# A change to a kernel

A Trainium2 kernel in raw Bass. Each change is traced through the code before it is run; then its result is given, and at the end why.

## The inputs

The reference program's inputs, by name, type and shape:

~~~text
L0_attn_hidden_states: float32 [4, 512, 256]
L0_attn_Wq: float32 [256, 256]
L0_attn_bq: float32 [256]
L0_attn_Wk: float32 [256, 64]
L0_attn_bk: float32 [64]
L0_attn_Wv: float32 [256, 64]
L0_attn_bv: float32 [64]
L0_attn_Wo: float32 [256, 256]
L0_attn_bo: float32 [256]
L0_ffn_ln_w: float32 [256]
L0_ffn_ff_ln_w: float32 [256]
L0_ffn_wq: float32 [256, 2048]
L0_ffn_wk: float32 [256, 512]
L0_ffn_wv: float32 [256, 512]
L0_ffn_wo: float32 [2048, 256]
L0_ffn_wg: float32 [256, 16]
L0_ffn_w1: float32 [16, 256, 256]
L0_ffn_w3: float32 [16, 256, 256]
L0_ffn_w2: float32 [16, 256, 256]
L1_attn_q_kernel: float32 [256, 2048]
L1_attn_k_kernel: float32 [256, 512]
L1_attn_v_kernel: float32 [256, 512]
L1_attn_out_kernel: float32 [2048, 256]
L1_ffn_in_gamma: float32 [256]
L1_ffn_in_beta: float32 [256]
L1_ffn_agg_w: float32 [256, 256]
L1_ffn_agg_b: float32 [256]
L1_ffn_pn_gamma: float32 [256]
L1_ffn_pn_beta: float32 [256]
L1_ffn_d1_w: float32 [256, 1024]
L1_ffn_d1_b: float32 [1024]
L1_ffn_d2_w: float32 [1024, 256]
L1_ffn_d2_b: float32 [256]
L1_ffn_bc_w: float32 [256, 256]
L1_ffn_bc_b: float32 [256]
L1_ffn_gate_w: float32 [256, 256]
L1_ffn_gate_b: float32 [256]
L1_ffn_out_gamma: float32 [256]
L1_ffn_out_beta: float32 [256]
~~~

## The kernel

This version passes the check below. Parts that the changes do not touch are left out, as marked.

~~~python
import itertools
import numpy as np
import concourse.bass as bass
from concourse import mybir
from contextlib import ExitStack
P = 128
B, S, D = 4, 512, 256
T = S // P
NT = B * T
KC = D // P
E, TOPK, H = 16, 4, 256
HC = H // P
KV = 4
# ... lines 14 to 18 left out
QW = 512
KW = 128
# ... lines 21 to 43 left out
        self.sem, self.n = sem, 0
    def up(self, by=1):
        self.n += by
        return (self, self.n)
# ... lines 48 to 52 left out
    def wait_ge(self, *values):
        flat, most = list(values), {}
        while flat:
            v = flat.pop()
            if isinstance(v, list):
                flat.extend(v)
            elif v is not None and v[1] > max(self.met.get(v[0], 0), most.get(v[0], 0)):
                most[v[0]] = v[1]
        for count, value in most.items():
            self.eng.wait_ge(count.sem, value)
            self.met[count] = value
class Own:
    def __init__(self, made):
        self.made, self.n = made, 0
    def turn(self):
        self.n += 1
        return (self.made, self.n - 1)
# ... lines 70 to 73 left out
        self.before, self.full, self.free = (bank.empty, bank.uses - 1), (bank.filled, bank.uses), (bank.empty, bank.uses)
# ... lines 75 to 80 left out
    def take(self):
        self.n += 1
        return Use(self.banks[(self.n - 1) % len(self.banks)])
class Slot:
    def __init__(self, ap, after):
        self.ap, self.after, self.users = ap, after, []
class Ring:
    def __init__(self, aps):
        self.slots, self.n = [Slot(a, []) for a in aps], 0
    def take(self):
        i = self.n % len(self.slots)
        self.slots[i] = Slot(self.slots[i].ap, self.slots[i].users)
        self.n += 1
        return self.slots[i]
class Step:
    def __init__(self, kind, of=None):
        self.kind, self.of = kind, of
# ... lines 98 to 103 left out
def cols(c0, n):
    return slice(c0, c0 + n)
class Plan:
    def __init__(self, nc, io, out, ctx):
        self.nc, self.io, self.out, self.ctx = nc, io, out, ctx
        self.order = []
        self.scalar_made, self.vector_made, self.pool_made = (self.count(n) for n in ("scalar_made", "vector_made", "pool_made"))
        banks = [ctx.enter_context(nc.psum_tensor(f"bank{i}", [P, BANK], F32)) for i in range(8)]
# ... lines 112 to 114 left out
        self.ident = top("ident", [P, P])
# ... lines 116 to 136 left out
        def sb(name, shape, dt=F32):
            return stack.enter_context(self.nc.sbuf_tensor(f"{prefix}_{name}", shape, dt, side=side))
        return sb
    def step(self, kind, of=None):
        s = Step(kind, of)
        self.order.append(s)
        return s
# ... lines 144 to 146 left out
        s.made = [self.pool_made.up() for _ in range(2)]
# ... lines 148 to 160 left out
        s.after = [(b.empty, b.uses) for b in self.banks]
# ... lines 162 to 169 left out
        s.count, s.after = self.stage_loaded[i], slot.after
        slot.loaded = s.count.up(16 * len(pieces))
        return slot
    def split(self, slot, width, hi, lo, after=None, view=lambda a: a):
        s = self.step("split")
        s.raw, s.hi, s.lo, s.loaded, s.after = view(slot.ap[:, 0:width]), hi, lo, slot.loaded, after
        s.hi_made, s.lo_made = self.scalar_made.up(), self.pool_made.up()
        slot.users.append(s.lo_made)
        return s.lo_made
    def norm_buffers(self, sb, name, parts=P, tiles=T):
# ... lines 180 to 187 left out
        s.norm, s.tiles, s.eps, s.ready, s.after = norm, tiles, eps, ready, norm.read
# ... lines 189 to 193 left out
    def feature_major(self, srcs, ready, ring, hi, lo, scale=None, scale_ready=None, after=None):
        made, turned = [], []
# ... lines 196 to 206 left out
    def attention(self, ph, wide, roomy, ahead):
        nc, io = self.nc, self.io
        stack = ExitStack()
        sb = self.allocator(stack, f"p{ph}", ("left", "right")[ph % 2])
        A = Phase()
        A.wide = wide
        A.hd = hd = 128 if wide else 64
        A.nk = nk = KW // hd
# ... lines 215 to 217 left out
        A.scale = 1.0 / float(np.sqrt(hd))
# ... lines 219 to 232 left out
        A.n_all = sb("n_tiles", [P, 4 * D])
# ... lines 234 to 236 left out
        A.w_hi, A.w_lo = (sb(f"w_{s}", [P, 2, KC * WQKV], F32R) for s in ("hi", "lo"))
        A.o_hi, A.o_lo = (sb(f"o_{s}", [P, 2, KV * D], F32R) for s in ("hi", "lo"))
        A.cs, A.sn = sb("cos", [P, T, hd]), sb("sin", [P, T, hd])
        A.lnw = sb("lnw", [P, KC])
        A.mask = sb("mask", [P, 2 * P if wide else S], BF16)
# ... lines 242 to 244 left out
        s.after, s.count = fence, self.count(f"p{ph}_const")
        s.cos, s.sin = (io["rope1_cos"], io["rope1_sin"]) if wide else (io["rope0_cos"], io["rope0_sin"])
        s.norm_w = None if wide else io["L0_ffn_ln_w"]
        A.const = s.count.up(32 if wide else 48)
        s.zeroed, A.masked = self.pool_made.up(), self.pool_made.up()
        if wide:
            A.masked = self.pool_made.up()
        w_ready, o_ready, w_used, o_used = {}, {}, {}, {}
# ... lines 253 to 260 left out
            self.fence()
        A.aT_hi, A.aT_lo = (sb(f"aT_{s}", [P, B, KC, S], F32R) for s in ("hi", "lo"))
        rope_a = Ring([sb(f"rope_a{i}", [P, QW + KW])[:, :] for i in range(2)])
        rope_b = Ring([sb(f"rope_b{i}", [P, QW + KW])[:, :] for i in range(1)])
        tm = Ring([sb(f"tm{i}", [P, QW + nk * P])[:, :] for i in range(2)])
        v_sb = Ring([sb(f"v{i}", [P, T, KW])[:, :, :] for i in range(3)])
        q_st = Ring([sb(f"q{i}", [P, 8, P], F32R)[:, :, :] for i in range(5)])
# ... lines 268 to 274 stand in the diff
        n_tile = Ring([A.n_all[:, i * D:(i + 1) * D] for i in range(4)])
        if wide:
            sring, tring, wring = (Banks(self.banks[i:j]) for i, j in ((0, 2), (2, 4), (4, 8)))
        else:
            sring, tring = Banks(self.banks[0:4]), Banks(self.banks[4:8])
            wring = tring
        aT_ready, r2_read = {}, [None]
# ... lines 282 to 309 left out
        def prepare(c, b, unit):
# ... lines 311 to 315 left out
            rotated = {}
# ... lines 317 to 321 left out
        def products_of(c, b, unit, t, rotated):
            s = self.step("q_product", A)
            s.c, s.b, s.t, s.use, s.ready = c, b, t, wring.take(), [aT_ready[b], w_ready[c]]
            qb = s.use
            yield
            s = self.step("q_rotate", A)
            s.c, s.b, s.t, s.qb, s.kb, s.ready = c, b, t, qb, wring.take(), [aT_ready[b], w_ready[c]]
# ... lines 329 to 350 stand in the diff
            s.use, s.q = wring.take(), q_st.take()
            s.hi_made = self.scalar_made.up()
            yield
            k = self.step("k_turn", A)
            k.t, k.tm, k.q, k.q_use, k.q_hi = t, s.tm, s.q, s.use, s.hi_made
            k.use, k.k, k.hi_made = wring.take(), unit.k, self.scalar_made.up()
            s.tm.users.append(k.use.full)
            yield
            lo = self.step("k_low", A)
# ... lines 360 to 385 left out
        def exponentials():
            for sc in waiting:
                s = self.step("exp", A)
                s.o, s.j, s.use, s.prob, s.max_made = sc.o, sc.j, sc.use, sc.prob, sc.max_made
                sc.o.exps.append(sc.use.free)
            waiting.clear()
        def normalise(o):
            s = self.step("normalise", A)
            s.o, s.exps = o, o.exps
            s.inverted = self.vector_made.up()
# ... lines 396 to 401 stand in the diff
            if kt == o.nkt - 1:
                for pr in o.probs:
                    pr.users.append(s.use.full)
            o.prT.append(s.prT)
# ... lines 406 to 428 stand in the diff
            s.i = o.b * T + o.t
            s.res_ready = self.res_ready[s.i]
            self.res_ready[s.i] = s.use.free
            if not wide and o.c == NU - 1:
                done.append(s.i)
                if o.t % 2 or o.b == B - 1 and o.t == 2:
                    routing.append(self.route(self.routed, list(done), wring, 0 if (o.b, o.t) == (B - 1, T - 1) else 3))
                    done.clear()
# ... lines 437 to 445 left out
        made = Phase()
# ... lines 447 to 449 left out
        prev = settled = full = None
        pend = []
        for n_u, (c, b) in enumerate(units):
            unit = made
# ... lines 454 to 473 left out
            if not wide and (c, b) == (NU - 1, 0):
                self.routed = self.router(ph, A.rows, A.n_all, [x.users for x in n_tile.slots] + [self.sorted_clear], self.sorted_clear)
            for t, g in steps:
                if (t, g) == steps[-1] and c == 0 and b + 2 < B:
                    next(normed[b + 2])
                cur = group(c, b, unit, t, g)
                nturn = prev.nkt if prev else 0
# ... lines 481 to 491 stand in the diff
                    project_out(settled)
                    settled = None
                beside()
                if not wide:
                    scores(cur, 2, 3)
                for kt in range(0, min(2, nturn)):
                    turn(prev, kt)
# ... lines 499 to 504 stand in the diff
                    weighed = None
                for kt in range(2, nturn):
                    turn(prev, kt)
                exponentials()
                if wide:
                    scores(cur, 3)
                    exponentials()
                beside()
                settled = weighed
                pend = pend + [prev] if prev else []
                full = None
                if prev and prev.g == nk - 1:
                    full, pend = pend, []
                if g == nk - 1:
                    unit.q[t].users.append(cur.scored)
                prev = cur
            unit.k.users.append(cur.scored)
            for _ in back:
# ... lines 523 to 534 stand in the diff
        s = self.step("blank", A)
        s.zeroed, A.blanked = self.pool_made.up(), self.vector_made.up()
        s.after = self.tables_made
        A.blank_count = self.count(f"p{ph}_blanked")
    def clear(self, A, e):
        s = self.step("clear", A)
        s.e, s.after = e, self.sorted_read
# ... lines 542 to 561 left out
        s.count, s.after, s.tables = self.count(f"p{ph}_lnw"), w_free, self.tables_made
# ... lines 563 to 569 left out
        R.free = w_free
# ... lines 571 to 579 left out
        s.tiles, s.ready, s.after = tiles, [self.res_ready[i] for i in tiles], R.read.norm
# ... lines 581 to 593 left out
        s.n, s.padded, s.after = n, padded, R.read.norm
# ... lines 595 to 601 left out
        s.slots, s.ready, s.use = slots, made, ring.take()
        turn = s.use
        yield
        s = self.step("route_turned", R)
        s.n, s.use, s.hT = n, turn, R.hT.take()
# ... lines 607 to 609 left out
        s.n, s.hT, s.ready, s.use = n, hT, turn.free, ring.take()
# ... lines 611 to 614 left out
        s.n, s.use, s.after = n, logits, R.read.small
# ... lines 616 to 622 left out
        s.n, s.ready, s.use = n, picked, ring.take()
# ... lines 624 to 626 left out
        s.n, s.use, s.counted, s.slots, s.exped, s.place = n, ranks, R.counted, slots, exped, R.place.take()
# ... lines 628 to 630 left out
        s.inverted, s.placed = self.vector_made.up(), self.vector_made.up()
        s.gated = [self.vector_made.up() for _ in tiles]
        R.counted, R.read.small = s.use.free, [s.placed, s.use.free]
        ready = [s.placed, s.gated]
        yield
        s = self.step("route_send", R)
        s.slots, s.place, s.ready, s.clear = slots, place, ready, R.clear
# ... lines 638 to 649 left out
        sb = self.allocator(stack, f"p{ph}", ("left", "right")[ph % 2])
        yield
        A = Phase()
        R = self.routed
        fence = self.fence()
        A.w = sb("w", [P, E, EW])
        A.jump = sb("jump", [P, TOPK * TOPK - 1])
        A.upto = sb("upto", [P, E, E])
        A.day = sb("day", [P, 2])
        A.start = sb("start", [P, 2, E])
        A.iota = sb("iota", [P, 2 + 2 * E + TOPK * TOPK - 1], I32)
# ... lines 661 to 666 left out
        A.gate = sb("gate", [P, LATER])
        A.pick = sb("pick", [P, E])
        A.over = sb("over", [P, E, TOPK * TOPK - 1])
        A.cnt, A.ov, A.end, A.beg, A.lo, A.inn, A.w1 = (sb(n, [P, E]) for n in ("cnt", "ov", "end", "beg", "lo", "inn", "w1"))
        A.cum = sb("cum", [P, E, E])
        A.three, A.sums, A.list = sb("three", [P, 3, E]), sb("sums", [P, 3]), sb("list", [P, 2])
        A.li = sb("li", [1, 2 * P], I32)
        A.which = sb("which", [P, LATER + 1, E], BF16)
        A.one = sb("one", [P, LATER + 1, E])
        A.xin = sb("xin", [P, NT, D])
        upring, turnring, yring = Banks(self.banks[0:2]), Banks(self.banks[2:6]), Banks(self.banks[6:8])
        A.w_count = [self.count(f"p{ph}_w{e}") for e in range(E)]
# ... lines 679 to 681 left out
        s.after = fence
        s.upto = [self.pool_made.up() for _ in range(2)]
        s.iotas = [self.pool_made.up() for _ in range(5)]
        A.tables = [self.vector_made.up() for _ in range(3)]
# ... lines 686 to 737 left out
        A.add_count, A.added = [self.count(f"p{ph}_add{i}") for i in range(2)], [list(R.all_saved), list(self.saved)]
# ... lines 739 to 781 left out
    def small_attention(self, ph, ahead):
        io = self.io
        stack = ExitStack()
        sb = self.allocator(stack, f"p{ph}", ("left", "right")[ph % 2])
        A = Phase()
# ... lines 787 to 789 left out
        A.w_hi, A.w_lo = (sb(f"w_{s}", [P, KC, WW], F32R) for s in ("hi", "lo"))
        A.b_raw, A.sign, A.fill = sb("b_raw", [2, QK]), sb("sign", [2, 1]), sb("fill", [2, S])
        A.b_hi, A.b_st, A.ones = sb("b_hi", [2, QK], F32R), sb("b_st", [2, QK], F32R), sb("ones", [2, S], F32R)
        A.bv, A.bo = sb("bv", [P, KD]), sb("bo", [P, D])
# ... lines 794 to 800 left out
        s.after, s.count = self.boundary, self.count(f"p{ph}_const")
# ... lines 802 to 808 left out
        for to, x in (by_group(0, D), by_group(D, KD), (lambda a: a[..., QK:WW], lambda a: a[..., QK:WW])):
# ... lines 810 to 812 left out
        s.parts = [(lambda a, f=to: f(a[:, :]), lambda a, f=x: f(a[:, :])) for to, x in (by_group(0, D), by_group(D, KD))]
# ... lines 814 to 819 left out
        A.q_st = [sb(f"q_st{i}", [P, SKV, S], F32R) for i in range(2)]
        A.k_st = [sb(f"k_st{i}", [P, SKV, S], F32R) for i in range(2)]
        v_aug = Ring([sb(f"v_aug{i}", [P, T, SKV, VR])[:, :, :, :] for i in range(2)])
        s = self.step("small_ones", A)
        s.after, s.ones, s.count = fence, ones, self.count(f"p{ph}_ones")
# ... lines 825 to 833 left out
        prT = Ring([sb(f"prT{i}", [P, S])[:, :] for i in range(12)])
# ... lines 835 to 837 left out
        oT_hi, oT_lo = (Ring([sb(f"oT_{s}{i}", [P, KC, S], F32R)[:, :, :] for i in range(1)]) for s in ("hi", "lo"))
        norms = [self.norm_buffers(sb, f"ln{b}") for b in range(B)]
        n_tile = Ring([sb(f"n_tile{i}", [P, D])[:, :] for i in range(4)])
        sring, tring = Banks(self.banks[0:3]), Banks(self.banks[3:6])
        oring, wring, first_ring = Banks(self.banks[6:7]), Banks(self.banks[7:8]), Banks(self.banks[3:6] + self.banks[7:8])
# ... lines 843 to 954 left out
        def attend(b, qt):
# ... lines 956 to 958 left out
            def value(kv, kt, exps, ob, half):
# ... lines 960 to 966 left out
                weighed = s.use.full if kt == T - 1 else self.values_weighed.up()
# ... lines 968 to 982 left out
            for g in range(2):
                kv = qt * 2 + g
                ob = []
                for kt in range(T):
                    exps = []
# ... lines 988 to 999 left out
        def tail(b):
            oh, ol = oT_hi.take(), oT_lo.take()
            otm = o_tm_of[b]
            o_ready, turned = [], None
# ... lines 1004 to 1052 left out
    def thought(self, ph, final, roomy, ahead):
# ... lines 1054 to 1090 left out
        wring, cring = Banks(self.banks[0:6]), Banks(self.banks[6:8])
# ... lines 1092 to 1106 left out
        def gates(b):
            layer_norm(norm, [b * T + t for t in range(T - 1)])
            yield
            hi, lo = uT_hi.take(), uT_lo.take()
# ... lines 1111 to 1246 left out
def tensor_program(pe, plan):
    w = Gate(pe)
    ident = plan.ident
    experts_at = {e: e * EW for e in range(E)}
    w.wait_ge(plan.constants_made)
    for s in plan.order:
# ... lines 1253 to 1255 left out
        elif s.kind == "feature":
            w.wait_ge(s.use.before)
# ... lines 1258 to 1261 left out
        elif s.kind in ("q_product", "q_rotate"):
# ... lines 1263 to 1266 left out
            w.wait_ge(use.before, *s.ready)
            for k in range(KC):
                hi, lo = A.aT_hi[:, s.b, k, tok], A.aT_lo[:, s.b, k, tok]
# ... lines 1270 to 1273 left out
        elif s.kind == "q_turn":
            w.wait_ge(s.use.before, s.ready)
# ... lines 1276 to 1278 left out
        elif s.kind == "k_turn":
            w.wait_ge(s.use.before)
# ... lines 1281 to 1283 left out
        elif s.kind == "scores":
# ... lines 1285 to 1288 left out
            w.wait_ge(*(h.use.before for h in s.heads), *s.ready)
# ... lines 1290 to 1295 left out
                        ins.then_inc(h.use.full[0].sem)
        elif s.kind == "turn":
            o = s.o
            w.wait_ge(s.use.before)
            for j in range(KV):
                w.wait_ge(o.norms[j])
                ins = pe.transpose(s.use.ap[:, j * P:(j + 1) * P], o.probs[j].ap[:, s.kt * P:(s.kt + 1) * P], ident[:, :])
# ... lines 1303 to 1308 stand in the diff
                    w.wait_ge(o.prT_made[kt], o.u.v_made[o.t])
                    ins = pe.matmul(s.use.ap[cols(o.g * A.hd, A.hd), :], o.u.v.ap[:, o.k0 + kt, cols(o.g * A.hd, A.hd)],
                                    o.prT[kt].ap, start=kt == 0, stop=kt == first.nkt - 1)
            ins.then_inc(s.use.full[0].sem)
        elif s.kind == "project_out":
            c = s.o.c
            ohi = A.o_hi[:, c % 2, :].rearrange("p (j n) -> p j n", j=KV)
            olo = A.o_lo[:, c % 2, :].rearrange("p (j n) -> p j n", j=KV)
            out = s.use.ap[:, 0:D]
            w.wait_ge(s.use.before, *s.ready)
            for j in range(KV):
                hi, lo = s.hi.ap[:, cols(j * P, P)], s.lo.ap[:, cols(j * P, P)]
# ... lines 1321 to 1324 left out
        elif s.kind == "small_product":
            part, out = cols(s.c0, s.width), s.use.ap[0:s.width, :]
            w.wait_ge(s.use.before, *s.ready)
# ... lines 1328 to 1334 left out
        elif s.kind == "small_values":
            tok, part, out = cols(s.t * P, P), cols(D + KD, KD), s.use.ap[:, s.t * KD:(s.t + 1) * KD]
            w.wait_ge(s.use.before)
# ... lines 1338 to 1343 left out
        elif s.kind == "maximum":
            w.wait_ge(s.use.before, *s.ready)
# ... lines 1346 to 1348 left out
        elif s.kind == "store_maxima":
            w.wait_ge(s.use.before, s.lo, s.hi)
# ... lines 1351 to 1353 left out
        elif s.kind == "attend":
            rows = cols(s.r * RT, ROWS + 2)
            w.wait_ge(s.use.before, s.ready)
            pe.matmul(s.use.ap, A.k_st[s.b % 2][rows, s.kv, cols(s.kt * P, P)], A.q_st[s.b % 2][rows, s.kv, :],
                      start=True, stop=True).then_inc(s.use.full[0].sem)
        elif s.kind == "value":
            w.wait_ge(s.use.before, A.zeroed, *s.v_ready)
# ... lines 1361 to 1441 left out
        elif s.kind == "list_spread":
            w.wait_ge(s.turned.before, s.counted[-1])
# ... lines 1444 to 1446 left out
            for i, use in enumerate(s.uses):
                w.wait_ge(use.before, s.whiched)
# ... lines 1449 to 1451 left out
        elif s.kind == "block_turn":
            o = s.o
            w.wait_ge(o.turned.before, o.loaded)
# ... lines 1455 to 1457 left out
        elif s.kind == "block_up":
            o, k = s.o, s.half
            at = experts_at[o.i]
            w.wait_ge(o.up.before, o.turned.free, s.w_ready)
# ... lines 1462 to 1469 left out
        elif s.kind == "block_aturn":
            o = s.o
            w.wait_ge(o.at.before, o.up.free)
# ... lines 1473 to 1475 left out
        elif s.kind == "block_down":
            o = s.o
            at = experts_at[o.i]
            w.wait_ge(o.down.before, o.at.free)
# ... lines 1480 to 1483 left out
def scalar_program(act, plan):
    w = Gate(act)
    made = plan.scalar_made.sem
    for s in plan.order:
# ... lines 1488 to 1490 left out
        elif s.kind == "split":
            w.wait_ge(s.loaded, s.after)
            act.activation(s.hi, s.raw, ACT.Copy).then_inc(made)
        elif s.kind == "feature":
            w.wait_ge(s.use.full, *s.after)
            act.activation(s.hi, s.use.ap, ACT.Copy, scale=s.scale).then_inc(made)
        elif s.kind == "normed":
            for t, i in enumerate(s.tiles):
# ... lines 1499 to 1506 stand in the diff
        elif s.kind == "k_turn":
            w.wait_ge(s.use.full, s.k.after)
            act.activation(s.k.ap[:, 0, 0:A.nk, cols(s.t * P, P)], s.use.ap[:, 0:A.nk * P].rearrange("p (g n) -> p g n", g=A.nk),
                           ACT.Copy, scale=A.scale).then_inc(made)
        elif s.kind == "exp":
            sm, j = s.o.sm.ap, s.j
            w.wait_ge(s.max_made, s.prob.after, s.o.sm.after)
            act.activation(s.prob.ap[:, 0:s.o.w], s.use.ap[:, 0:s.o.w], ACT.Exp, bias=sm[:, 0, j:j + 1], scale=-1.0,
                           accum_out=sm[:, 1, j:j + 1]).then_inc(s.use.free[0].sem)
# ... lines 1516 to 1524 stand in the diff
            for out, x in s.parts:
                act.activation(out(A.b_hi), x(A.b_raw), ACT.Copy).then_inc(made)
        elif s.kind == "small_parts":
            r = slice(0, s.width)
            w.wait_ge(s.use.full, s.pp.after)
            act.activation(s.pp.ap[r, 0, :], s.use.ap[r, :], ACT.Copy, scale=s.sc).then_inc(made)
        elif s.kind == "store_maxima":
            w.wait_ge(s.use.full, s.after)
            act.activation(A.nm_p[s.qt % 2][:, :], s.use.ap[0:16, :], ACT.Copy).then_inc(s.use.free[0].sem)
# ... lines 1534 to 1536 left out
        elif s.kind == "value" and s.o:
            w.wait_ge(s.use.full, s.o.after)
            act.activation(s.o.ap, s.use.ap, ACT.Copy).then_inc(s.use.free[0].sem)
        elif s.kind == "thought_columns":
            w.wait_ge(s.use.full, s.after)
            act.activation(A.tT[:, :, :], s.use.ap[:, 0:KC * B].rearrange("p (k b) -> p k b", k=KC),
                           ACT.Copy).then_inc(s.use.free[0].sem)
# ... lines 1544 to 1550 left out
        elif s.kind == "broadcast":
            w.wait_ge(s.use.full)
            act.activation(A.bcast[:, s.b, :], s.use.ap[:, 0:D], ACT.Copy).then_inc(s.use.free[0].sem)
# ... lines 1554 to 1559 left out
        elif s.kind == "route_turned":
            n = s.n * D
            w.wait_ge(s.use.full, s.hT.after)
            act.activation(s.hT.ap[:, 0:n], s.use.ap[:, 0:n], ACT.Copy).then_inc(s.use.free[0].sem)
# ... lines 1564 to 1566 left out
        elif s.kind == "list_spread":
            for i, use in enumerate(s.uses):
                n = (LATER + 1) // 2
                w.wait_ge(use.full)
                act.activation(A.one[:, i * n:(i + 1) * n, :].rearrange("p d e -> p (d e)"), use.ap,
                               ACT.Copy).then_inc(use.free[0].sem)
        elif s.kind == "block_turn":
            o = s.o
            w.wait_ge(o.turned.full, o.hT.after)
            act.activation(o.hT.ap, o.turned.ap[:, 0:D], ACT.Copy).then_inc(o.turned.free[0].sem)
# ... lines 1577 to 1580 left out
def vector_program(dve, plan):
# ... lines 1582 to 1584 left out
    for s in plan.order:
# ... lines 1586 to 1599 left out
        elif s.kind == "feature":
            w.wait_ge(s.hi_made, *s.after)
            dve.scalar_tensor_tensor(s.lo, s.use.ap, s.scale, s.hi.bitcast(F32), ALU.mult, ALU.subtract).then_inc(s.use.free[0].sem)
        elif s.kind == "normed":
            n = s.norm
            w.wait_ge(s.rooted, s.r2_read)
            dve.tensor_tensor(A.r2[:, :], n.mv[:, :, 1], n.rs[:, :], ALU.mult).then_inc(made)
            w.wait_ge(s.squared[0])
            dve.tensor_tensor(n.ve[:, :], A.r2[:, :], n.rs[:, :], ALU.mult).then_inc(made)
            w.wait_ge(s.squared[1])
            dve.tensor_scalar(n.ve[:, :], n.ve[:, :], RMS_EPS, None, ALU.add).then_inc(made)
            for t, i in enumerate(s.tiles):
                w.wait_ge(s.saved, s.ready[t])
                dve.tensor_scalar(res[:, i, :], res[:, i, :], n.mv[:, t, 0:1], n.rs[:, t:t + 1],
                                  ALU.subtract, ALU.mult).then_inc(made)
        elif s.kind == "normed_wide":
            n = s.norm
            for t, i in enumerate(s.tiles):
                w.wait_ge(s.rooted, s.ready[t], s.slots[t].after)
                dve.tensor_scalar(s.slots[t].ap, res[:, i, :], n.mv[:, t, 0:1], n.rs[:, t:t + 1],
                                  ALU.subtract, ALU.mult).then_inc(made)
        elif s.kind in ("q_rotate", "k_rotate"):
            hd, hf = A.hd, A.hd // 2
            use, width, at = (s.qb, QW, 0) if s.kind == "q_rotate" else (s.kb, KW, QW)
            heads = width // hd
            x = use.ap[:, 0:width].rearrange("p (h d) -> p h d", d=hd)
            a = s.ra.ap[:, at:at + width].rearrange("p (h d) -> p h d", d=hd)
            b = s.rb.ap[:, at:at + width].rearrange("p (h d) -> p h d", d=hd)
            c_all = A.cs[:, s.t, 0:hd].unsqueeze(1).to_broadcast([P, heads, hd])
            s_left = A.sn[:, s.t, 0:hf].unsqueeze(1).to_broadcast([P, heads, hf])
            s_right = A.sn[:, s.t, hf:hd].unsqueeze(1).to_broadcast([P, heads, hf])
            w.wait_ge(use.full, A.const, s.ra.after)
# ... lines 1632 to 1639 stand in the diff
            dve.tensor_tensor(s.q.ap[:, 4:8, :], x, s.q.ap[:, 0:4, :].bitcast(F32), ALU.subtract).then_inc(s.q_use.free[0].sem)
        elif s.kind == "k_low":
            tok = cols(s.t * P, P)
            w.wait_ge(s.hi_made, s.k.after)
            dve.scalar_tensor_tensor(s.k.ap[:, 1, 0:A.nk, tok], s.use.ap[:, 0:A.nk * P].rearrange("p (g n) -> p g n", g=A.nk),
                                     A.scale, s.k.ap[:, 0, 0:A.nk, tok].bitcast(F32),
                                     ALU.mult, ALU.subtract).then_inc(s.use.free[0].sem)
        elif s.kind == "scores":
            o = s.o
            w.wait_ge(A.masked)
            for h in s.heads:
                x = h.use.ap[:, 0:o.w]
                w.wait_ge(h.use.full, o.sm.after)
                dve.tensor_tensor_reduce(x, x, A.mask[:, A.mask.shape[1] - o.w:], -1.0, FAR, ALU.add, ALU.min,
                                         o.sm.ap[:, 0, h.j:h.j + 1]).then_inc(made)
        elif s.kind == "normalise":
            o = s.o
            w.wait_ge(*s.exps)
            dve.reciprocal(o.sm.ap[:, 2, :], o.sm.ap[:, 1, :]).then_inc(made)
            w.wait_ge(s.inverted)
# ... lines 1660 to 1665 stand in the diff
        elif s.kind == "project_out":
            w.wait_ge(s.use.full, s.res_ready)
            dve.tensor_tensor(res[:, s.i, :], s.use.ap[:, 0:D], res[:, s.i, :], ALU.add).then_inc(s.use.free[0].sem)
        elif s.kind == "small_normed":
            n, t = s.norm, s.t
            w.wait_ge(s.rooted, s.ready, s.slot.after)
            dve.tensor_scalar(s.slot.ap, res[:, s.i, :], n.mv[:, t, 0:1], n.rs[:, t:t + 1],
                              ALU.subtract, ALU.mult).then_inc(made)
        elif s.kind == "small_bias":
            for made_hi, (out, x) in zip(s.rounded, s.parts):
                w.wait_ge(made_hi, s.signed, s.loaded)
                dve.scalar_tensor_tensor(out(A.b_st), out(A.b_hi).bitcast(F32), A.sign[:, 0:1], x(A.b_raw), ALU.mult, ALU.add).then_inc(made)
        elif s.kind == "small_parts":
            r = slice(0, s.width)
            w.wait_ge(s.hi_made)
            dve.scalar_tensor_tensor(s.pp.ap[r, 1, :], s.use.ap[r, :], s.sc, s.pp.ap[r, 0, :].bitcast(F32),
                                     ALU.mult, ALU.subtract).then_inc(s.use.free[0].sem)
# ... lines 1683 to 1692 left out
        elif s.kind == "store_maxima":
# ... lines 1694 to 1698 left out
            dve.tensor_tensor(two[:, :, :, 1, :], x, A.nm_hi[:, :, :, :].bitcast(F32), ALU.subtract).then_inc(made)
        elif s.kind == "finish":
# ... lines 1701 to 1703 left out
            dve.reciprocal(rr, view[:, :, :, SD]).then_inc(made)
            w.wait_ge(s.inverted)
            dve.tensor_tensor(dst, view[:, :, :, 0:SD], rr.unsqueeze(3).to_broadcast([P, T, KV, SD]), ALU.mult).then_inc(s.use.free[0].sem)
# ... lines 1707 to 1709 left out
        elif s.kind == "thought_normed":
            n = s.norm
            for t, i in enumerate(s.tiles):
                w.wait_ge(s.rooted, s.ready[t])
                dve.tensor_scalar(A.u[:, i, :], res[:, i, :], n.mv[:, t, 0:1], n.rs[:, t:t + 1],
                                  ALU.subtract, ALU.mult).then_inc(made)
# ... lines 1716 to 1718 left out
        elif s.kind == "thought_ln":
            n = s.norm
            w.wait_ge(s.loaded, s.aggregated)
            dve.scalar_tensor_tensor(s.dst, s.src, n.mv[:, 0, 0:1], s.gamma[:, :], ALU.subtract, ALU.mult).then_inc(made)
# ... lines 1723 to 1828 left out
            def step():
                t = next(done)
                return t
# ... lines 1832 to 1893 left out
def pool_program(pool, plan):
    w = Gate(pool)
    made = plan.pool_made.sem
    own = Own(plan.pool_made)
    for s in plan.order:
# ... lines 1899 to 1901 left out
        elif s.kind == "constants":
            w.wait_ge(own.turn())
            pool.memset(plan.ident[:, :], 0.0).then_inc(made)
            w.wait_ge(s.zeroed)
            w.wait_ge(own.turn())
            pool.affine_select(out=plan.ident[:, :], in_=plan.ident[:, :], compare_op=ALU.not_equal, fill=1.0, base=0,
                               pattern=[[-1, P]], channel_multiplier=1).then_inc(made)
            w.wait_ge(own.turn())
            pool.memset(plan.half[:, :], -0.5).then_inc(made)
            w.wait_ge(own.turn())
            pool.memset(plan.every[:, :], 1.0).then_inc(made)
            w.wait_ge(own.turn())
            pool.memset(plan.earlier[:, :], 1.0).then_inc(made)
            w.wait_ge(own.turn())
            pool.affine_select(out=plan.earlier[:, :], in_=plan.earlier[:, :], compare_op=ALU.is_gt, fill=0.0, base=0,
                               pattern=[[1, P]], channel_multiplier=-1).then_inc(made)
            w.wait_ge(own.turn())
            pool.iota(plan.row_ids[:, :], [[CAP, E]], 1, 0).then_inc(made)
            w.wait_ge(own.turn())
            pool.iota(plan.token[:, :], [[P, NT + 1]], 0, 1).then_inc(made)
        elif s.kind == "split":
            w.wait_ge(s.hi_made)
            w.wait_ge(own.turn())
            pool.tensor_tensor(s.lo, s.raw, s.hi.bitcast(F32), ALU.subtract).then_inc(made)
        elif s.kind == "statistics":
            n = s.norm
            w.wait_ge(s.padded)
            w.wait_ge(own.turn())
            pool.tensor_tensor(n.rs[:, :], n.ve[:, :], plan.half[0:n.p, 0:n.n], ALU.pow).then_inc(made)
        elif s.kind == "attention_constants":
            w.wait_ge(own.turn())
            pool.memset(A.mask[:, :], 0.0).then_inc(made)
            w.wait_ge(s.zeroed)
            w.wait_ge(own.turn())
# ... lines 1936 to 1938 left out
            if A.wide:
                w.wait_ge(own.turn())
                pool.affine_select(out=A.mask[:, :P], in_=A.mask[:, :P], compare_op=ALU.is_ge, fill=NEG, base=0,
                                   pattern=[[1, P]], channel_multiplier=-1).then_inc(made)
        elif s.kind == "normed":
            w.wait_ge(s.squared[2])
            w.wait_ge(own.turn())
            pool.tensor_tensor(A.r2[:, :], s.norm.ve[:, :], plan.half[:, 0:T], ALU.pow).then_inc(made)
        elif s.kind == "k_rotate":
            nk, hd = A.nk, A.hd
            w.wait_ge(s.qb.free, s.tm.after)
            w.wait_ge(own.turn())
            pool.tensor_tensor(s.tm.ap[:, 0:QW], s.ra.ap[:, 0:QW], s.rb.ap[:, 0:QW], ALU.add).then_inc(made)
# ... lines 1952 to 1960 stand in the diff
            w.wait_ge(own.turn())
            pool.memset(A.sign[:, :], -1.0).then_inc(made)
            w.wait_ge(own.turn())
            pool.memset(A.sign[0:1, :], 0.0).then_inc(made)
        elif s.kind == "small_fills":
            for i, v in enumerate(s.v_aug):
                w.wait_ge(own.turn())
                pool.memset(v, 0.0).then_inc(made)
                w.wait_ge(s.v_zeroed[i])
                w.wait_ge(own.turn())
                pool.memset(v[:, :, :, SD], 1.0).then_inc(made)
            w.wait_ge(own.turn())
# ... lines 1973 to 1979 left out
        elif s.kind == "small_out":
            w.wait_ge(s.use.free, s.const)
            w.wait_ge(own.turn())
            pool.tensor_tensor(plan.res[:, s.i, :], plan.res[:, s.i, :], A.bo[:, :], ALU.add).then_inc(made)
        elif s.kind == "thought_constants":
            w.wait_ge(own.turn())
            pool.memset(A.sel[:, :, :], 0.0).then_inc(made)
            w.wait_ge(s.zeroed)
            w.wait_ge(own.turn())
            pool.affine_select(out=A.sel[:, :, :], in_=A.sel[:, :, :], compare_op=ALU.not_equal, fill=1.0, base=0,
                               pattern=[[-1, B], [0, P]], channel_multiplier=1).then_inc(made)
        elif s.kind == "gate_bias":
            w.wait_ge(*s.ready)
            for i in s.tiles:
                w.wait_ge(own.turn())
                pool.tensor_tensor(plan.res[:, i, :], plan.res[:, i, :], A.ob[:, :], ALU.add).then_inc(made)
        elif s.kind == "weight":
            w.wait_ge(*s.ready)
            for i in range(s.b * T, (s.b + 1) * T):
                w.wait_ge(own.turn())
                pool.tensor_tensor(A.gt[:, i, :], A.gt[:, i, :], A.bcast[:, s.b, :], ALU.mult).then_inc(made)
        elif s.kind == "blank":
            w.wait_ge(own.turn())
# ... lines 2003 to 2005 left out
        elif s.kind == "route_root":
            n = s.n
            w.wait_ge(s.padded, s.after, own.turn())
# ... lines 2009 to 2194 left out
~~~

## The check

Each version is built for the chip and then run in the instruction-level simulator with its race detector on. The run must end, and the outputs must be finite and agree with the reference within bounds. A version can fail by a data race, a semaphore race, a deadlock, NaN or inf, wrong values, a read of memory that it has not written, or a refusal by the build. The simulator fills memory that was never written with NaN and refuses most reads of bytes that still belong to an earlier tile.

## Change 1, to the kernel above

~~~diff
--- before.py
+++ after.py
@@ -268,7 +268,10 @@
         k_st = Ring([sb(f"k{i}", [P, 2, 2, S], F32R)[:, :, :, :] for i in range(2)])
         prob = Ring([sb(f"prob{i}", [P, S])[:, :] for i in range(8)])
         prT = Ring([sb(f"prT{i}", [P, KV * P])[:, :] for i in range(8)])
-        oT_hi, oT_lo = (Ring([sb(f"oT_{s}{i}", [P, KV * P], F32R)[:, :] for i in range(2)]) for s in ("hi", "lo"))
+        oT_hi, oT_lo = (Ring([sb(f"oT_{s}{i}", [P, KV * P], F32R)[:, :] for i in range(2 if wide else 1)]) for s in ("hi", "lo"))
+        if not wide:
+            oT = Ring([sb("oT", [P, KV * P])[:, :]])
+            inverse = Ring([sb(f"inverse{i}", [P, KV, nk])[:, :, :] for i in range(3)])
         small = Ring([sb(f"small{i}", [P, 3, KV])[:, :, :] for i in range(3)])
         norm = self.norm_buffers(sb, "ln")
         A.r2 = sb("rms", [P, T])
@@ -329,22 +332,18 @@
             s.ra, s.rb, s.tm = rope_a.take(), rope_b.take(), tm.take()
             kb = s.kb
             w_used[c] = kb.full
+            v = self.step("v_copy", A)
+            v.t, v.kb, v.v, v.made = t, kb, unit.v, self.scalar_made.up()
+            unit.v_made.append(v.made)
             yield
             k = self.step("k_rotate", A)
-            k.t, k.kb, k.qb, k.ra, k.rb, k.tm = t, kb, qb, s.ra, s.rb, s.tm
-            k.rotated = self.vector_made.up()
+            k.t, k.kb, k.qb, k.ra, k.rb, k.tm, k.v_made = t, kb, qb, s.ra, s.rb, s.tm, v.made
             k.q_sum, k.k_sum = self.pool_made.up(), self.pool_made.up()
             s.ra.users.append(k.k_sum)
             s.rb.users.append(k.k_sum)
             rotated[t] = s.tm, k.k_sum
-            if wide:
-                yield
-            v = self.step("v_copy", A)
-            v.t, v.kb, v.v, v.rotated = t, kb, unit.v, k.rotated
-            unit.v_made.append(kb.free)
             yield
-            if not wide:
-                yield
+            yield
         def turned_of(unit, t, rotated):
             s = self.step("q_turn", A)
             s.tm, s.ready = rotated
@@ -396,6 +395,17 @@
             o.norms = [self.vector_made.up() for _ in range(KV)]
             o.sm.users.append(o.norms[-1])
             o.prT, o.prT_made = [], []
+        def invert(o):
+            s = self.step("invert", A)
+            if o.g == 0:
+                o.inverse = inverse.take()
+            else:
+                o.inverse = pend[-1].inverse
+            s.o, s.exps, s.inverse = o, o.exps, o.inverse
+            o.inverted = self.vector_made.up()
+            o.sm.users.append(o.inverted)
+            o.norms = o.exps
+            o.prT, o.prT_made = [], []
         def turn(o, kt):
             s = self.step("turn", A)
             s.o, s.kt, s.use, s.prT = o, kt, tring.take(), prT.take()
@@ -406,23 +416,41 @@
             o.prT_made.append(s.use.free)
         def weigh(os):
             s = self.step("weigh", A)
-            s.os, s.use, s.hi, s.lo = os, wring.take(), oT_hi.take(), oT_lo.take()
-            s.hi_made = self.scalar_made.up()
+            s.os, s.spread = os, None
+            if not wide:
+                s.spread, s.inverse, s.inverted = wring.take(), os[0].inverse, [o.inverted for o in os]
+                s.inverse.users.append(s.spread.full)
+            s.use = wring.take()
+            if wide:
+                s.hi, s.lo, s.hi_made = oT_hi.take(), oT_lo.take(), self.scalar_made.up()
             for o in os:
                 for x in o.prT:
                     x.users.append(s.use.full)
                 if o.g == nk - 1 and o.t == T - 1:
                     o.u.v.users.append(s.use.full)
             return s
+        def divide(wd):
+            s = self.step("divide", A)
+            s.use, s.spread = wd.use, wd.spread
+            s.x = wd.x = oT.take()
         def low_parts(wd):
-            s = self.step("low_parts", A)
-            s.use, s.hi, s.lo, s.hi_made = wd.use, wd.hi, wd.lo, wd.hi_made
+            if wide:
+                s = self.step("low_parts", A)
+                s.use, s.hi, s.lo, s.hi_made = wd.use, wd.hi, wd.lo, wd.hi_made
+                wd.made = wd.use.free
+            else:
+                s = self.step("parts", A)
+                s.x, s.divided = wd.x, wd.spread.free
+                s.hi, s.lo = wd.hi, wd.lo = oT_hi.take(), oT_lo.take()
+                s.hi_made, s.lo_made = self.scalar_made.up(), self.pool_made.up()
+                wd.x.users.append(s.lo_made)
+                wd.made = s.lo_made
             return wd
         def project_out(wd):
             o = wd.os[0]
             s = self.step("project_out", A)
             s.o, s.hi, s.lo, s.use = o, wd.hi, wd.lo, wring.take()
-            s.ready = [wd.use.free, o_ready[o.c]]
+            s.ready = [wd.made, o_ready[o.c]]
             wd.hi.users.append(s.use.full)
             wd.lo.users.append(s.use.full)
             o_used[o.c] = s.use.full
@@ -481,11 +509,11 @@
                 scores(cur, *((0,) if wide else (0, 1)))
                 weighed = weigh(full) if full else None
                 if prev:
-                    normalise(prev)
+                    (normalise if wide else invert)(prev)
                 beside()
                 exponentials()
                 if weighed:
-                    weighed = low_parts(weighed)
+                    (low_parts if wide else divide)(weighed)
                 if wide:
                     scores(cur, 1)
                 if settled:
@@ -499,6 +527,8 @@
                 exponentials()
                 if wide:
                     scores(cur, 2)
+                elif weighed:
+                    low_parts(weighed)
                 beside()
                 if wide and weighed:
                     project_out(weighed)
@@ -523,12 +553,14 @@
                 pass
         if settled:
             project_out(settled)
-        if full:
-            project_out(low_parts(weigh(full)))
-        normalise(prev)
+        (normalise if wide else invert)(prev)
         for kt in range(prev.nkt):
             turn(prev, kt)
-        project_out(low_parts(weigh(pend + [prev])))
+        for os in ([full] if full else []) + [pend + [prev]]:
+            weighed = weigh(os)
+            if not wide:
+                divide(weighed)
+            project_out(low_parts(weighed))
         self.routing = itertools.chain(*routing)
         stack.close()
     def blank_rows(self, A, ph):
@@ -1303,6 +1335,12 @@
             ins.then_inc(s.use.full[0].sem)
         elif s.kind == "weigh":
             first = s.os[0]
+            if s.spread:
+                w.wait_ge(s.spread.before, *s.inverted)
+                for j in range(KV):
+                    ins = pe.matmul(s.spread.ap[:, j * P:(j + 1) * P], s.inverse.ap[:, j, :].unsqueeze(2).to_broadcast([P, A.nk, A.hd]),
+                                    ident[:, :], start=True, stop=True)
+                ins.then_inc(s.spread.full[0].sem)
             w.wait_ge(s.use.before)
             for kt in range(first.nkt):
                 for o in s.os:
@@ -1499,8 +1537,8 @@
                 w.wait_ge(s.centred[t], s.rms, s.slots[t].after)
                 act.activation(s.slots[t].ap, plan.res[:, i, :], ACT.Copy, scale=A.r2[:, t:t + 1]).then_inc(made)
         elif s.kind == "v_copy":
-            w.wait_ge(s.rotated, s.v.after)
-            act.activation(s.v.ap[:, s.t, :], s.kb.ap[:, KW:2 * KW], ACT.Copy).then_inc(s.kb.free[0].sem)
+            w.wait_ge(s.kb.full, s.v.after)
+            act.activation(s.v.ap[:, s.t, :], s.kb.ap[:, KW:2 * KW], ACT.Copy).then_inc(made)
         elif s.kind == "q_turn":
             w.wait_ge(s.use.full, s.q.after)
             act.activation(s.q.ap[:, 0:4, :], s.use.ap.rearrange("p (j n) -> p j n", j=QW // P), ACT.Copy).then_inc(made)
@@ -1516,9 +1554,15 @@
         elif s.kind == "turn":
             w.wait_ge(s.use.full, s.prT.after)
             act.activation(s.prT.ap, s.use.ap, ACT.Copy).then_inc(s.use.free[0].sem)
-        elif s.kind == "weigh":
+        elif s.kind == "weigh" and A.wide:
             w.wait_ge(s.use.full, s.hi.after)
             act.activation(s.hi.ap, s.use.ap, ACT.Copy).then_inc(made)
+        elif s.kind == "divide":
+            w.wait_ge(s.use.full, s.x.after)
+            act.activation(s.x.ap, s.use.ap, ACT.Copy).then_inc(s.use.free[0].sem)
+        elif s.kind == "parts":
+            w.wait_ge(s.divided, s.hi.after)
+            act.activation(s.hi.ap, s.x.ap, ACT.Copy).then_inc(made)
         elif s.kind == "small_bias":
             w.wait_ge(s.loaded, s.filled)
             act.activation(A.ones[:, :], A.fill[:, :], ACT.Copy).then_inc(made)
@@ -1632,8 +1676,9 @@
             dve.tensor_tensor(a, x, c_all, ALU.mult)
             w.wait_ge(s.rb.after)
             dve.tensor_tensor(b[:, :, 0:hf], x[:, :, hf:hd], s_left, ALU.mult)
-            ins = dve.tensor_tensor(b[:, :, hf:hd], x[:, :, 0:hf], s_right, ALU.mult)
-            ins.then_inc(s.qb.free[0].sem if s.kind == "q_rotate" else made)
+            if s.kind == "k_rotate":
+                w.wait_ge(s.v_made)
+            dve.tensor_tensor(b[:, :, hf:hd], x[:, :, 0:hf], s_right, ALU.mult).then_inc(use.free[0].sem)
         elif s.kind == "k_turn":
             x = s.q_use.ap.rearrange("p (j n) -> p j n", j=QW // P)
             w.wait_ge(s.q_hi, s.q.after)
@@ -1660,6 +1705,13 @@
             for j in range(KV):
                 dve.tensor_scalar(o.probs[j].ap[:, 0:o.w], o.probs[j].ap[:, 0:o.w], o.sm.ap[:, 2, j:j + 1], None,
                                   ALU.mult).then_inc(made)
+        elif s.kind == "invert":
+            o = s.o
+            w.wait_ge(*s.exps, s.inverse.after)
+            dve.reciprocal(s.inverse.ap[:, :, o.g], o.sm.ap[:, 1, :]).then_inc(made)
+        elif s.kind == "divide":
+            w.wait_ge(s.spread.full, s.use.free)
+            dve.tensor_tensor(s.x.ap, s.x.ap, s.spread.ap, ALU.mult).then_inc(s.spread.free[0].sem)
         elif s.kind == "low_parts":
             w.wait_ge(s.hi_made, s.lo.after)
             dve.tensor_tensor(s.lo.ap, s.use.ap, s.hi.ap.bitcast(F32), ALU.subtract).then_inc(s.use.free[0].sem)
@@ -1952,9 +2004,13 @@
             to = s.tm.ap[:, QW:QW + nk * P].rearrange("p (g r d) -> p g r d", g=nk, r=nk)
             a, b = (x.ap[:, QW:QW + KW].rearrange("p (g d) -> p g d", g=nk).unsqueeze(2).to_broadcast([P, nk, nk, hd])
                     for x in (s.ra, s.rb))
-            w.wait_ge(s.rotated)
+            w.wait_ge(s.kb.free)
             w.wait_ge(own.turn())
             pool.tensor_tensor(to, a, b, ALU.add).then_inc(made)
+        elif s.kind == "parts":
+            w.wait_ge(s.hi_made, s.lo.after)
+            w.wait_ge(own.turn())
+            pool.tensor_tensor(s.lo.ap, s.x.ap, s.hi.ap.bitcast(F32), ALU.subtract).then_inc(made)
         elif s.kind == "small_bias":
             w.wait_ge(own.turn())
             pool.memset(A.fill[:, :], 1.0).then_inc(made)
~~~

### Trace

1. The diff, hunk by hunk.
 - Rings: narrow `oT_hi`/`oT_lo` go from 2 slots to 1; `oT` (1 slot, [128, 512] F32) and `inverse` (3 slots, [128, 4, 2]) are new.
 - `products_of`: `v_copy` moves before `k_rotate`, with a scalar count; `k.rotated` goes.
 - `invert` replaces `normalise` in narrow phases.
 - `weigh` takes a second bank, `spread`; `divide` and `parts` are new steps.
 - `project_out` waits on `wd.made`.
 - Main loop and tail: calls reordered.
 - TensorE: four matmuls into `spread`. ScalarE: `v_copy`, `divide`, `parts`. VectorE: rotation increments, `invert`, `divide`. Pool: a `kb.free` wait and `parts`.

2. Space. Two [128, 512] F32R slots go, 2 × 2048 = 4096 bytes per partition. `oT` adds 2048 and `inverse` 3 × 32 = 96. The narrow phase shrinks by 1952 bytes; wide is unchanged.

3. Counts of `made`.
 - VectorE: `k.rotated = self.vector_made.up()` goes, and so does `made` in `s.qb.free[0].sem if ... else made`. `invert` has one `up` and one increment.
 - ScalarE: `v.made` has one `up`, matched by `.then_inc(made)`. Narrow `weigh` drops `hi_made`, and `s.kind == "weigh" and A.wide` drops its instruction. `parts` adds one of each.
 - Pool: `parts` has one `up`, one `own.turn()` and one increment.
 Each `up` stands beside its own step, so counts and program order agree.

4. Bank counts for `kb`. Formerly `v_copy` incremented `kb.free`; now only the last rotation multiply does, through `use.free[0].sem`. `q_rotate` takes `use = s.qb`, as before. Could `kb.free` rise before `v_copy` has read columns 128..255? `w.wait_ge(s.v_made)` precedes the incrementing instruction, so no. The two earlier multiplies carry no increment, but they precede it on the same strict FIFO VectorE queue and write other bytes. Pool waits on `kb.free`, which covers the columns of `a` and `b` it reads.

5. Can `v_copy` and `k_rotate` overlap? `v_copy` waits `s.kb.full, s.v.after`; VectorE waits `use.full`, `A.const`, `s.ra.after`. The wait on `v_made` comes only before the third multiply, so ScalarE may read columns 128..255 of the bank while VectorE reads 0..127. No bytes are written, so this is not a data race on values. The Trainium skill's PSUM page does count two engines reading one bank and quadrant together as a collision, with wrong data on the chip. The old order excluded it. This stays an open risk: whether the check's detector reports two reads is not shown by any printed line.

6. `inverse`. Group g = 0 takes a slot and writes `[:, :, 0]`. At g = 1, `pend[-1]` must be the g = 0 partner: `pend = pend + [prev]` ran at the end of the previous trip, and `pend` empties only after g = 1. So the slot is shared, and both columns are written before `weigh`, which waits on both `inverted` values. Its reader is recorded by `s.inverse.users.append(s.spread.full)`. Pair 3 reuses pair 0's slot, and pair 0 was weighed long before; `invert` waits on `s.inverse.after`.

7. Statistics. `invert` reads `sm[:, 1, :]` after all `s.exps`, and `o.sm.users.append(o.inverted)` protects reuse. `o.norms = o.exps`: entries are appended for heads 0, 1, then 2, 3, so `o.norms[j]` is head j's exponential completion. TensorE's `turn` waits for it and reads the unnormalised probability; the last turn still guards `prob` reuse.

8. Values. `weigh` output has partition g·64 + d and column j·128 + token. Each new stationary operand is `inverse[:, j, :]` repeated [128, 2, 64]; against the identity it gives partition g·64 + d, column token, equal to `inverse[token, j, g]`. The layouts match, so division after the weighted sum equals division before it. Four `start=True` matmuls share a bank but own disjoint columns and none accumulates later, so cleared bits do no harm. All operands are F32 in SBUF, output in PSUM, 512 columns at most. The repeat is in the free dimensions; the partition step stays one row.

9. Is `divide` legal and ordered? ScalarE copies `use` into `x` after `s.x.after`; VectorE waits `s.spread.full, s.use.free` and multiplies SBUF `x` by PSUM `spread`, so there is one PSUM input. Then `spread.free` rises, each bank being freed once. `parts` waits `s.divided` on ScalarE; Pool waits `s.hi_made` and reads only SBUF. `project_out` waits for `lo_made`, which follows `hi_made`.

10. Single slots. In a trip the order is `weigh`, `invert`, `divide`, `project_out(settled)`, then `low_parts(weighed)`. The previous `hi`/`lo` gain `s.use.full` as user before the next `oT_hi.take()`. The previous `x` gained `lo_made` before the next `oT.take()`. No wait points at a later step. `divide` returns nothing, but its result is not assigned, so `weighed` survives.

11. Can the four narrow banks 4..7 lock? `weigh` takes `spread` and `use`, then one `beside()` runs, then `divide` frees both. A block would need a fourth take after `spread` before `divide`, so three takes inside that `beside()`. Each printed generator segment takes at most one bank, such as `q_product`, `q_rotate` (kb), `q_turn`, `k_turn`. One held across the new two-bank `weigh` also fits: qb, `spread`, `use`, kb fill exactly four, and the `q_rotate` step frees qb. The body of `beside` is left out, so the verdict rests on the printed segments.

12. Tail. Narrow: the last `prev` inside the loop has g = 0, so `full` is None; after `invert` and the turns, `weigh`, `divide`, `low_parts`, `project_out` run once. The preceding `settled` was projected first, so the one `hi` slot is recorded. Wide: `full` is the last but one group, now weighed after the last group's turns. At no more than four turns each, two groups hold at most 8 `prT` slots, the ring's size, so no take waits on the later `weigh`.

13. `v_made`. It now holds scalar counts in order of t, so waiting on `v_made[o.t]` covers all earlier key tiles on the strict FIFO ScalarE queue. `v_copy` waits for `s.v.after`, as before.

14. Weighing. Counts, layouts, slots and tail close. The riskiest new access is VectorE's rotation of `kb` beside the ScalarE copy; `w.wait_ge(s.v_made)` closes its release against TensorE's overwrite. The read against read in one bank is the leading possible fault, as a reported bank conflict; second is a lock over the four narrow banks. Neither is established by a printed line, so the forecast is a pass with reduced confidence.

Verdict before the run: it passes the check (chance of passing: 62 in 100).

### Result

The version was refused by the build.

~~~text
AssertionError: matmul: the stationary operand (lhsT) lowers to [[8, 128], [1, 2], [0, 64]], which must be a [K, M] pattern with exactly one free dimension (got 3 dims including the partition dim); slice or rearrange lhsT so its free dims merge (the compiler back end: "RHS AP can only have one free dimension")
  line 2248, in kernel: build(nc, io, out)
  line 2222, in build: block.tensor(lambda pe: tensor_program(pe, plan))
  line 2222, in <lambda>: block.tensor(lambda pe: tensor_program(pe, plan))
  line 1341, in tensor_program: ins = pe.matmul(s.spread.ap[:, j * P:(j + 1) * P], s.inverse.ap[:, j, :].unsqueeze(2).to_broadcast([P, A.nk, A.hd]),
~~~

## Trying a fix

The build stops at line 1341, the spread matmul that the change added to `weigh`. `inverse` is [P, KV, nk] with rows of 4 × 2 = 8 elements, so `inverse[:, j, :]` repeated to [P, 2, 64] lowers to [8, 128] for the partitions, [1, 2] for g and [0, 64] for d. A step of 1 over 2 values followed by a step of 0 over 64 cannot merge, so the stationary operand keeps two free dimensions where one is allowed. A repair has to supply one such dimension while keeping out[g·64 + d, token]. Swapping the operands would transpose the result, and storing the repeated values would cost space. One matmul per g, repeating one column 64 times into its own 64 output partitions, suffices. No other printed stationary operand is a broadcast.

~~~diff
--- before.py
+++ after.py
@@ -1339,6 +1339,8 @@
                 w.wait_ge(s.spread.before, *s.inverted)
                 for j in range(KV):
-                    ins = pe.matmul(s.spread.ap[:, j * P:(j + 1) * P], s.inverse.ap[:, j, :].unsqueeze(2).to_broadcast([P, A.nk, A.hd]),
-                                    ident[:, :], start=True, stop=True)
+                    for g in range(A.nk):
+                        ins = pe.matmul(s.spread.ap[cols(g * A.hd, A.hd), j * P:(j + 1) * P],
+                                        s.inverse.ap[:, j, g:g + 1].to_broadcast([P, A.hd]),
+                                        ident[:, :], start=True, stop=True)
                 ins.then_inc(s.spread.full[0].sem)
             w.wait_ge(s.use.before)
~~~

Each stationary operand should now lower to [8, 128], [0, 64], with one free dimension. The outputs start at partitions 0 and 64, as the weighted sums' outputs already do, and the eight regions are disjoint and never accumulated. The last matmul still carries the single increment, so no count or space changes. The remaining risks are a refusal of a zero step in the stationary operand and a race or lock that the build error hid. Chance of passing: 77 in 100.

The patched version failed with a data race.

~~~text
PsumBankConflict: PSUM bank conflict (core 0): Activation READ(bank7) and the earlier DVE READ(bank7) both use PSUM bank 7, partitions 0-31, and nothing orders them: the earlier instruction is DVE instruction #25 and engine Activation is only synchronized with DVE instructions through #20. Two engines may not access one 2048-byte PSUM bank within the same 32-partition quadrant at the same time, reads included and whether or not their bytes overlap (here partitions 0-127 on DVE and 0-127 on Activation): the bank is one single-ported RAM per partition and the hardware does not arbitrate. On trn2 the NEFF runs to completion and NRT reports TRAINIUM_NC_ERROR_TYPE_PSUM_COLLISION (NRT_EXEC_COMPLETED_WITH_ERR, code 1004), a colliding read can return corrupted data and a colliding Activation or DVE write is mostly dropped; measured for every pairing of a PE write, an Activation read or write and a DVE read or write in one block, clean across quadrants and across banks. Order the two with a semaphore wait, or put them on different banks. (neuron-cc's scheduler fences such pairs, in a pass con
~~~

### A second try, on top of the first

The first fault is gone: the build accepts the split matmuls, and the simulator shows a fault that the refusal had hidden. Activation and DVE both read bank 7, quadrant 0-31, with DVE instruction #25 the earlier read and Activation synchronized only through #20. This is very likely the pair from step 5: `v_copy` and the rotation of `kb`. After the change both start on `kb.full`, and `w.wait_ge(s.v_made)` stands only before the third multiply, so the first two can overlap the copy. Before the change the copy waited for `rotated`. With both reads left on the one `kb` bank, a repair has to order all three multiplies against the copy. Restoring `rotated` would undo the new release by VectorE, so the existing wait moves before the first multiply. The other printed new pair, `divide`, already waits on `s.use.free` and reads another bank on VectorE.

~~~diff
--- before.py
+++ after.py
@@ -1676,9 +1676,9 @@
             s_right = A.sn[:, s.t, hf:hd].unsqueeze(1).to_broadcast([P, heads, hf])
             w.wait_ge(use.full, A.const, s.ra.after)
+            if s.kind == "k_rotate":
+                w.wait_ge(s.v_made)
             dve.tensor_tensor(a, x, c_all, ALU.mult)
             w.wait_ge(s.rb.after)
             dve.tensor_tensor(b[:, :, 0:hf], x[:, :, hf:hd], s_left, ALU.mult)
-            if s.kind == "k_rotate":
-                w.wait_ge(s.v_made)
             dve.tensor_tensor(b[:, :, hf:hd], x[:, :, 0:hf], s_right, ALU.mult).then_inc(use.free[0].sem)
         elif s.kind == "k_turn":
~~~

Every VectorE read of `kb` now follows the finished ScalarE copy, and `kb.free` still rises only after both readers. The `v_copy` step precedes `k_rotate` in the plan and the same wait already stood inside that step, so no count changes and a new cycle is unlikely. What remains is another unordered bank pair in left-out lines, or a lock over the four narrow banks that this early failure hid. Chance of passing: 85 in 100.

The patched version passed the check.

The pass confirms the per-group matmuls and bears out the `kb` pair, which the try could call only very likely because the message names neither step; the patched version was not run on a chip. Moving one wait cures the second fault with no more order than two readers of one bank need. It gives up the overlap of `v_copy` with the first two rotation multiplies. The printed lines show no other place to mend.

## Why change 1 failed

Two free dimensions such as these, of 2 and 64 values, merge only if the outer step equals the inner step times the inner count; 0 × 64 is 0, not 1. The build's assertion supplies the rule that a stationary operand may keep one. Before the change `weigh` gave TensorE no broadcast: `normalise` scaled the probabilities on VectorE.

The second rule is in the Trainium skill's PSUM page: two engines must not access one bank and quadrant at once, reads included. The copy's former wait on `rotated` kept it.

On a chip. The build refuses this version, so no program exists and nothing reaches a chip.

The trace in hindsight. Step 8 went wrong. It wrote the operand out as "`inverse[:, j, :]` repeated [128, 2, 64]" and then passed it because "The repeat is in the free dimensions; the partition step stays one row." It took that for enough, and never lowered the pattern to steps and counts, so legality was closed without a rule for the stationary operand.

Step 5 saw ScalarE's copy and VectorE's first two multiplies reading one `kb` bank together, and left it open whether the check reports two reads. The second run shows that it does, and the patched version passes once that overlap is gone. The skill's rule was already at hand there, so the overlap should have counted as a fault. Step 14 still forecast a pass because neither of its two risks was "established by a printed line", and it named no operand risk at all.

To carry over. When a change adds a matmul whose stationary operand is a view with more than one free dimension, such as a broadcast, write the operand as step and count pairs and check that its free dimensions merge into one; an outer step of 1 over a repeat of step 0 does not. When it also lets two engines read one PSUM bank and quadrant with no wait between them, count that as a fault even though no byte is written.
